# A change to a kernel

A Trainium2 kernel in raw Bass. Each change is traced through the code before it is run; then its result is given, and at the end why.

## The inputs

From the reference program:

~~~python
kernel_name = 'mk_adaln_d1_jaxref_r4_1bcd97'
_drawn_inputs = setup_inputs
def setup_inputs(seed: int=0):
    np.random.seed(seed)
    _w = jnp.asarray
    def _L0_attn_setup():
        import jax, jax.numpy as jnp
        import numpy as np
        B, T, K, H = (2, 512, 256, 16)
        key = jax.random.key(seed)
        ks = jax.random.split(key, 9)
        sc = 0.02
        return {'x': jax.random.normal(ks[0], (B, T, K), dtype=jnp.float32), 'Wq_w': jax.random.normal(ks[1], (K, K), dtype=jnp.float32) * sc, 'Wq_b': jax.random.normal(ks[2], (K,), dtype=jnp.float32) * sc, 'Wk_w': jax.random.normal(ks[3], (K, K), dtype=jnp.float32) * sc, 'Wk_b': jax.random.normal(ks[4], (K,), dtype=jnp.float32) * sc, 'Wv_w': jax.random.normal(ks[5], (K, K), dtype=jnp.float32) * sc, 'Wv_b': jax.random.normal(ks[6], (K,), dtype=jnp.float32) * sc, 'Wo_w': jax.random.normal(ks[7], (K, K), dtype=jnp.float32) * sc, 'Wo_b': jax.random.normal(ks[8], (K,), dtype=jnp.float32) * sc}
    _L0_attn_in = _L0_attn_setup()
    def _L0_ffn_setup():
        import jax, jax.numpy as jnp
        import numpy as np
        E = 8
        K = 2
        D = 256
        B, N = (4, 1024)
        DC = 128
        key = jax.random.key(seed)
        ks = jax.random.split(key, 6)
        x = jax.random.normal(ks[0], (B, N, D), jnp.float32)
        cond = jax.random.normal(ks[1], (B, N, DC), jnp.float32)
        mask = jnp.ones((B, N), jnp.float32)
        W_shared = jax.random.normal(ks[2], (D, D), jnp.float32) * 0.02
        W_expert = jax.random.normal(ks[3], (D, D), jnp.float32) * 0.02
        W_gate = jax.random.normal(ks[4], (D, E - 1), jnp.float32) * 0.02
        bias = jnp.zeros((D,), jnp.float32)
        return dict(x=x, cond=cond, mask=mask, W_shared=W_shared, W_expert=W_expert, W_gate=W_gate, bias=bias)
    _L0_ffn_in = _L0_ffn_setup()
    _L0_c = _w((lambda *s: np.random.randn(*s).astype(np.float32) * 0.05)(4, 256))
    _L0_wmod = _w((lambda *s: np.random.randn(*s).astype(np.float32) * 0.05)(256, 6 * 256) * 256 ** (-0.5))
    _d = {'L0_attn_x': _L0_attn_in['x'], 'L0_attn_Wq_w': _L0_attn_in['Wq_w'], 'L0_attn_Wq_b': _L0_attn_in['Wq_b'], 'L0_attn_Wk_w': _L0_attn_in['Wk_w'], 'L0_attn_Wk_b': _L0_attn_in['Wk_b'], 'L0_attn_Wv_w': _L0_attn_in['Wv_w'], 'L0_attn_Wv_b': _L0_attn_in['Wv_b'], 'L0_attn_Wo_w': _L0_attn_in['Wo_w'], 'L0_attn_Wo_b': _L0_attn_in['Wo_b'], 'L0_ffn_cond': _L0_ffn_in['cond'], 'L0_ffn_mask': _L0_ffn_in['mask'], 'L0_ffn_W_shared': _L0_ffn_in['W_shared'], 'L0_ffn_W_expert': _L0_ffn_in['W_expert'], 'L0_ffn_W_gate': _L0_ffn_in['W_gate'], 'L0_ffn_bias': _L0_ffn_in['bias'], 'L0_c': _L0_c, 'L0_wmod': _L0_wmod}
    _x0 = _d['L0_attn_x']
    _d['L0_attn_x'] = jax.random.normal(jax.random.fold_in(jax.random.key(seed), 1), (4, 1024, 256), dtype=_x0.dtype)
    del _x0
    return _d
def setup_inputs(seed=0):
    import zlib
    import numpy as np
    out = dict(_drawn_inputs(seed))
    spreads = {'L0_ffn_bias': (0.0, 0.31)}
    factors = {'L0_attn_Wq_w': 8.0,
     'L0_attn_Wq_b': 8.0,
     'L0_attn_Wk_w': 8.0,
     'L0_attn_Wk_b': 8.0,
     'L0_attn_Wv_w': 8.0,
     'L0_attn_Wv_b': 8.0,
     'L0_attn_Wo_w': 8.0,
     'L0_attn_Wo_b': 8.0,
     'L0_ffn_W_gate': 8.0}
    for name, (base, spread) in spreads.items():
        noise = np.random.default_rng([zlib.crc32(name.encode()), seed]).standard_normal(out[name].shape)
        drawn = base * np.exp(spread * noise) if base else spread * noise
        out[name] = jnp.asarray(drawn.astype(out[name].dtype))
    for name, factor in factors.items():
        out[name] = (out[name] * factor).astype(out[name].dtype)
    return out
~~~

## The kernel

This version passes the check below. Parts that the changes do not touch are left out, as marked.

~~~python
from contextlib import ExitStack
import concourse.bass as bass
from concourse import mybir
from concourse.alu_op_type import AluOpType as ALU
ACT = mybir.ActivationFunctionType
AX = mybir.AxisListType
F32 = mybir.dt.float32
BF16 = mybir.dt.bfloat16
P = 128
B, T, D = 4, 1024, 256
H, DH = 16, 16
NB = T // P
KT = D // P
CH = 512
NC = T // CH
HG = 4
NG = H // HG
E_GATE = 7
# ... lines 19 to 22 left out
Q_PARTS = (0, 0, 1, 1, 0, 2)
K_PARTS = (0, 1, 0, 1, 2, 0)
ROWS = DH * len(Q_PARTS)
MROWS = 3
MOD_SA, MOD_CA, MOD_GA, MOD_SB, MOD_CB, MOD_GB = range(6)
# ... lines 28 to 38 left out
def units():
    out = []
    for c in range(NC):
        for j in range((c + 1) * CH // P):
            first = max(c * CH, j * P)
            out.append((c, j, first, (c + 1) * CH - first, j * P >= c * CH))
    return out
MAX_TILES = max_tiles()
UNITS = units()
NMT, NU = len(MAX_TILES), len(UNITS)
NEXP = 2 * NU
NDIAG = sum(u[4] for u in UNITS)
# ... lines 51 to 57 stand in the diff
        for c in range(NC):
            if (t, c) != (NG - 1, NC - 1):
                at.append((NU * t + CHUNK_END[c] + 2, ("turn", t, c)))
    at += [(WINDOWS[t][1], ("m", t)) for t in range(1, NG)]
    return at
def tiles_of_last():
    at = [(0, ("turn", NG - 1, NC - 1))]
# ... lines 65 to 70 left out
def tiles_of_next():
    at = [(22 + i // 2, ("h", 0, i)) for i in range(4)]
# ... lines 73 to 75 left out
def local_of_last():
    at = [(10, ("aggregate", 1))] + [(11, ("normalise", 1, i)) for i in range(2)]
    at += [(13 + i // 2, ("bias", 1, i)) for i in range(NB)]
    at += [(15, ("gate_soft",)), (16, ("gate_top", 0)), (16, ("gate_top", 1)), (17, ("gate_top", 2)),
           (17, ("gate_top", 3))]
    return at
# ... lines 82 to 88 stand in the diff
def max_tiles_by_unit(last):
    by_unit = [[] for _ in range(NSU)]
    for t, (u0, u1) in WINDOWS.items():
        if t == 0 and last:
# ... lines 93 to 107 left out
def step_plan(kind):
# ... lines 109 to 117 left out
    plan = []
    for u in range(NSU):
# ... lines 120 to 122 left out
        if u:
            own.append((0.7, ("weigh", (u - 1) // NU, (u - 1) % NU)))
        plan += [x for at, x in sorted(own + beside, key=lambda y: y[0])]
        plan += [("split_max", t) for t, w in WINDOWS.items() if ("score", t, NMT - 1) in scores[u]]
    plan.append(("weigh", NG - 1, NU - 1))
# ... lines 128 to 140 stand in the diff
        plan += [("on", i)] if i < NB else []
        plan += [("wo", i - 1)] if i else []
# ... lines 143 to 149 stand in the diff
        self.index = {x: n for n, x in enumerate(self.order)}
        self.all, self.act = len(self.order), sum(x[0] in ON_ACT for x in self.order)
        self.dve = self.all - self.act
    def taken(self, tile):
        upto = self.order[:self.index[tile] + 1]
        on_act = tile[0] in ON_ACT
        return on_act, sum((x[0] in ON_ACT) == on_act for x in upto)
START, END = start_plan(), end_plan()
STEPS = {kind: step_plan(kind) for kind in ("first", "middle", "last")}
TILES = {"start": Tiles(START), "end": Tiles(END), **{k: Tiles(p) for k, p in STEPS.items()}}
def counts_before(kind, b):
    start, first, middle, last = (TILES[k] for k in ("start", "first", "middle", "last"))
    def count(what):
        n = {"start": 0, "first": what(start)}
        n["middle"] = (b - 1) * what(middle) + what(start) + what(first)
        n["last"] = (B - 2) * what(middle) + what(start) + what(first)
        n["end"] = n["last"] + what(last)
        return n[kind]
    if kind != "middle":
        b = 1
    return count(lambda t: t.all), count(lambda t: t.act), count(lambda t: t.dve)
def adaln_block(nc, x, wq_t, wk_t, wv_t, wo_t, ws_t, we_t, wgate, bq, bk, bv, bo, bf, c_t, wmod, out):
    with ExitStack() as ctx:
        def sb(name, shape, dt=F32):
            return ctx.enter_context(nc.sbuf_tensor(name, shape, dt))
        def pb(name, shape, dt=F32):
            return ctx.enter_context(nc.psum_tensor(name, shape, dt))
        def sem(name):
            return ctx.enter_context(nc.semaphore(name))
# ... lines 179 to 182 left out
        def after(n):
            return n + 1
# ... lines 185 to 187 left out
        wo = sb("wo", [P, KT, D])
# ... lines 189 to 192 left out
        bqk = sb("bqk", [P, 2, KT])
        bv_bc = sb("bv_bc", [P, D])
        bob_bc = sb("bob_bc", [P, 2, D])
        gate_bc = sb("gate_bc", [P, B, 2, D])
        gbias = sb("gbias", [P, 2, D])
        modc = sb("modc", [P, 6, KT, B])
        ct = sb("ct", [P, KT, B])
        ect = sb("ect", [P, KT, B])
        silu = sb("silu", [P, KT, B])
        grow = sb("grow", [B, 2 * D])
        sel = sb("sel", [B, B, P])
# ... lines 204 to 208 left out
        xn = sb("xn", [P, NB, D])
        ht = sb("ht", [P, KT, T])
        stats = sb("stats", [P, NB, 6])
        mv = sb("mv", [P, NB, 2])
# ... lines 213 to 219 stand in the diff
        v = sb("v", [P, NB, H, DH + 1])
        qs = [sb(f"qs{t}", [ROWS + MROWS, HG, T], BF16) for t in range(NG)]
        ks = [sb(f"ks{t}", [ROWS + MROWS, HG, T], BF16) for t in range(NG)]
        mpart = sb("mpart", [P, HG, NB, 2])
        mx = sb("mx", [P, HG * NB])
        mrest = sb("mrest", [P, HG * NB])
# ... lines 226 to 231 stand in the diff
        ont = sb("ont", [P, 2, KT, P])
        x1 = sb("x1", [P, NB, D])
        logit = sb("logit", [P, NB, 8])
        lmax = sb("lmax", [P, NB])
        lexp = sb("lexp", [P, NB, 8])
        lsum = sb("lsum", [P, NB])
        score = sb("score", [P, NB, 8])
# ... lines 239 to 243 left out
        ps_t = [pb(f"ps_t{i}", [P, 2, CH]) for i in range(2)]
        work = [ps_t[i // 2][:, i % 2, :] for i in range(4)]
        ps_m = [pb(f"ps_m{i}", [P, CH]) for i in range(2)]
        ps_o = pb("ps_o", [P, CH])
# ... lines 248 to 253 stand in the diff
        c_exp = sem("c_exp")
        silu_step = sem("silu_step")
# ... lines 256 to 263 stand in the diff
        tile_mm = counted_sem("tile_mm")
        tile_act = counted_sem("tile_act")
        tile_dve = counted_sem("tile_dve")
# ... lines 267 to 270 left out
        p1_ready = counted_sem("p1_ready")
# ... lines 272 to 274 left out
        parts_stored = [counted_sem(f"parts_stored{i}") for i in range(KT)]
        stack_loaded = [counted_sem(f"stack_loaded{t}") for t in range(NG)]
        mrow_loaded = [counted_sem(f"mrow_loaded{t}") for t in range(NG)]
# ... lines 278 to 285 left out
        pv_done = counted_sem("pv_done")
        po_evac = counted_sem("po_evac")
        rec_ready = counted_sem("rec_ready")
        x1_biased = counted_sem("x1_biased")
        x1b_ready = counted_sem("x1b_ready")
        g_step = counted_sem("g_step")
# ... lines 292 to 298 stand in the diff
        def apart(engine):
            engine.nop(nofuse=True)
        def tile_wait(engine, kind, b, tile):
            engine.wait_ge(tile_mm, after(counts_before(kind, b)[0] + TILES[kind].index[tile] + 1))
        def bank_of(kind, tile):
            return work[TILES[kind].index[tile] % 4] if kind in ("start", "end") else ps_x[:, :]
# ... lines 305 to 317 left out
        def _(sp):
            def at_batch(b):
                return bass.ds(b, 1)
            def load_x(b, dst, loaded):
                sp.dma_start(dst[:, :, :], xv[at_batch(b)].rearrange("o p n d -> (o p) n d")).then_inc(loaded, 16)
# ... lines 323 to 341 left out
            def taken(kind, b, tile):
                sp.wait_ge(tile_dve, after(counts_before(kind, b)[2] + TILES[kind].taken(tile)[1]))
# ... lines 344 to 354 left out
            def part(kind, b):
# ... lines 356 to 371 left out
                if kind != "last":
                    sp.wait_ge(xn_ready[0], after(NB * this + NB))
# ... lines 374 to 378 left out
                if kind != "first":
                    store_out(kind, b, last, 1)
                    sp.wait_ge(out_stored, after(32 * this))
# ... lines 382 to 388 left out
                load_rows(kind, b, this, 3)
                if kind != "last":
                    store_parts(next_, 1)
# ... lines 392 to 410 stand in the diff
                sp.wait_ge(parts_stored[mt], after(96 * B))
        @block.gpsimd
        def _(pool):
            def consts():
                pool.memset(ident[:, :], 0.0).then_inc(pool_const, 1)
                pool.memset(ident_b[:, :], 0.0).then_inc(pool_const, 1)
                pool.memset(mask_b[:, :], 0.0).then_inc(pool_const, 1)
                pool.memset(sel[:, :, :], 0.0).then_inc(pool_const, 1)
                pool.memset(nhalf[:, :], -0.5).then_inc(pool_const, 1)
                pool.wait_ge(pool_const, 5)
                for m in (ident, ident_b):
                    pool.affine_select(out=m[:, :], in_=m[:, :], compare_op=ALU.not_equal, fill=1.0, base=0,
                                       pattern=[[-1, P]], channel_multiplier=1).then_inc(pool_const, 1)
                pool.affine_select(out=mask_b[:, :], in_=mask_b[:, :], compare_op=ALU.is_ge, fill=MASKED,
# ... lines 425 to 435 stand in the diff
                    for e, g in enumerate((ga, gb)):
                        pool.tensor_tensor(gbias[:, e:e + 1, :], bob_bc[:, e:e + 1, :], g,
                                           ALU.mult).then_inc(gbias_ready, 1)
                elif piece == 1:
                    for k in range(KT):
                        pool.tensor_tensor(wo_g[:, k:k + 1, :], wo[:, k:k + 1, :], ga, ALU.mult).then_inc(w_scaled, 1)
# ... lines 442 to 452 left out
            def add_bias(b, which, i):
                if which == 0 and i == 0:
                    pool.wait_ge(x1_loaded, after(16 * b + 16))
                    pool.wait_ge(gbias_ready, after(2 * b + 2))
                elif which == 1 and i == 0:
# ... lines 458 to 466 stand in the diff
            def third_part(b, n):
                mt, which, c = n // 4, n // 2 % 2, n % 2
                pool.wait_ge(p2_ready, after(8 * b + n + 1))
                pool.tensor_tensor(parts[:, which, 2, c * CH:(c + 1) * CH], rest[:, n % 2, :],
                                   parts[:, which, 1, c * CH:(c + 1) * CH], ALU.subtract).then_inc(p3_ready, 1)
            def mask_diagonal(b, t, u):
                pool.wait_ge(exp_done, after(NEXP * (NG * b + t) + 2 * u + 2))
                pr = probs[u % NP_BUF][:, :, 0:P]
                apart(pool)
                pool.affine_select(out=pr, in_=pr, compare_op=ALU.is_ge, fill=0.0, base=0,
                                   pattern=[[0, HG], [1, P]], channel_multiplier=-1).then_inc(diag_done, 1)
            def part(kind, b):
                nxt = 0 if kind == "start" else b + 1
                for what, *arg in plan_of(kind):
                    if what == "attend" and UNITS[arg[1]][4] and arg[2] == 1:
                        mask_diagonal(b, *arg[:2])
                    elif what == "aggregate":
                        s, = arg
                        rstd_of(s, b - 1 if s else nxt)
                    elif what == "scale":
                        scale_weights(kind, b, *arg)
# ... lines 488 to 500 stand in the diff
            def modulate(kind, b, batch, s, i):
                shift, scale = (MOD_SB, MOD_CB) if s else (MOD_SA, MOD_CA)
                k, ch = i // 2, i % 2
                tile_wait(act, kind, b, ("h", s, i))
                apart(act)
                act.activation(ht[:, k, ch * CH:(ch + 1) * CH], bank_of(kind, ("h", s, i)), ACT.Identity,
# ... lines 507 to 517 stand in the diff
                    act.wait_ge(pv_done, after(NSU * b + NU * t + u - NP_BUF + 1))
                act.wait_ge(st_mm, after(NEXP * (NG * b + t) + 2 * u + pr + 1))
                act.activation(probs[u % NP_BUF][:, 2 * pr:2 * pr + 2, 0:width], ps_t[pr][:, :, 0:width],
                               ACT.Exp, scale=SCORE_SCALE).then_inc(exp_done, 1)
            def part(kind, b):
                nxt = 0 if kind == "start" else b + 1
# ... lines 524 to 531 stand in the diff
                    elif what == "on":
                        i, = arg
                        tile_wait(act, kind, b, ("on", i))
                        act.activation(ont[:, i % 2, :, :],
                                       bank_of(kind, ("on", i))[:, 0:D].rearrange("p (k n) -> p k n", k=KT),
                                       ACT.Copy).then_inc(tile_act, 1)
# ... lines 538 to 546 stand in the diff
            def spread(a, n):
                return a[:, :].rearrange("p (i o) -> p i o", o=1).to_broadcast([P, NB, n])
            def statistics(s, src, i):
                dve.bn_stats(stats[:, i, :], src[:, i, :]).then_inc(ln_stats[s], 1)
# ... lines 551 to 555 left out
            def normalise(kind, b, s, half, batch, src):
                dve.wait_ge(ln_rstd[s], after(2 * batch + 2))
                before = counts_before(kind, b)[0]
                if kind in ("middle", "last") and s == 0:
                    before = before + TILES[kind].index[("h", 1, 3)] + 1
                if kind != "start":
                    dve.wait_ge(tile_mm, after(before))
# ... lines 563 to 577 stand in the diff
                dve.tensor_copy(parts[:, which, 1, c * CH:(c + 1) * CH],
                                rest[:, n % 2, :]).then_inc(p2_ready, 1)
            def values(kind, b, n):
                tile_wait(dve, kind, b, ("v", n))
# ... lines 582 to 594 left out
            def split_maxima(b, t):
                g = score_group(b, t)
                dve.wait_ge(s_red, after(NMT * g + NMT))
# ... lines 598 to 607 left out
                dve.tensor_tensor(m3[:, 2, :], mrest[:, :], m3[:, 1, :], ALU.subtract).then_inc(m3_ready, 1)
            def maxima_rows(kind, b, t):
                tile_wait(dve, kind, b, ("m", t))
                if kind != "start":
# ... lines 612 to 620 stand in the diff
                dve.reciprocal(rec[:, :, :].rearrange("p k h -> p (k h)"),
                               bank.rearrange("p (n r) -> p n r", r=2 * DH)[:, :, DH]).then_inc(rec_ready, 1)
                dve.wait_ge(rec_ready, after(NC * (NG * batch + t) + c + 1))
                k = CH // P
                for j in range(k):
                    ins = dve.tensor_tensor(on[:, k * c + j, HG * t:HG * t + HG, :],
                                            bank[:, j * P:(j + 1) * P].rearrange("p (h r) -> p h r", h=HG)[:, :, 0:DH],
                                            rec[:, j, :].rearrange("p (h o) -> p h o", o=1).to_broadcast([P, HG, DH]),
                                            ALU.mult)
                ins.then_inc(tile_dve, 1)
            def output(kind, b, batch, i):
                tile_wait(dve, kind, b, ("wo", i))
                if i == 0:
                    dve.wait_ge(x1_biased, after(NB * batch + NB))
                dve.tensor_tensor(x1[:, i, :], bank_of(kind, ("wo", i))[:, 0:D], x1[:, i, :],
                                  ALU.add).then_inc(tile_dve, 1)
                dve.wait_ge(tile_dve, after(counts_before(kind, b)[2] + TILES[kind].taken(("wo", i))[1]))
                statistics(1, x1, i)
            def linker(batch, done):
                step = [done]
                def link(ins):
                    step[0] += 1
                    ins.then_inc(g_step, 1)
                    dve.wait_ge(g_step, after(G_STEPS * batch + step[0]))
                return link
            def take_logits(kind, b):
                tile_wait(dve, kind, b, ("gate",))
# ... lines 648 to 650 left out
            def gate_softmax(kind, b, batch):
                link = linker(batch, 0)
                dve.wait_ge(tile_dve, after(counts_before(kind, b)[2] + TILES[kind].taken(("gate",))[1]))
                link(dve.tensor_reduce(lmax[:, :], logit[:, :, :], AX.X, ALU.max))
                dve.tensor_tensor(lexp[:, :, :], logit[:, :, :], spread(lmax, 8), ALU.subtract).then_inc(g_step, 2)
            def gate_top(batch, piece):
                link = linker(batch, (3, 6, 6 + NB // 2, 6 + NB)[piece])
                if piece == 0:
# ... lines 659 to 661 left out
                    dve.tensor_tensor(score[:, :, :], lexp[:, :, :], spread(lsum, 8), ALU.mult).then_inc(g_step, 1)
                elif piece in (1, 2):
                    dve.wait_ge(g_step, after(G_STEPS * batch + 6))
                    apart(dve)
                    for i in range((piece - 1) * NB // 2, piece * NB // 2):
                        dve.max(top8[:, i, :], score[:, i, :]).then_inc(g_step, 1)
# ... lines 668 to 673 left out
            def finish(kind, b, batch, i):
                if i == 0:
                    dve.wait_ge(x1b_ready, after(NB * batch + NB))
                tile_wait(dve, kind, b, ("ffn", i))
                bank = bank_of(kind, ("ffn", i))
                dve.scalar_tensor_tensor(out=y[:, i % 2, :], in0=bank[:, D:2 * D], scalar=wsum[:, i:i + 1],
# ... lines 680 to 692 stand in the diff
                dve.wait_ge(mod_step, 1)
                for m in (MOD_CA, MOD_CB):
                    dve.tensor_scalar(modc[:, m, :, :], modc[:, m, :, :], 1.0, None, ALU.add).then_inc(mod_step, 1)
                dve.tensor_copy(grow[:, :], ps_o[0:B, :]).then_inc(mod_step, 1)
                dve.wait_ge(mod_step, 4)
                dve.tensor_scalar(gsign, grow[:, :], 0.0, 2.0, ALU.is_ge, ALU.mult).then_inc(mod_step, 1)
                dve.scalar_tensor_tensor(out=gabs, in0=grow[:, :], scalar=-1.0, in1=grow[:, :],
                                         op0=ALU.mult, op1=ALU.max).then_inc(mod_step, 1)
                dve.wait_ge(mod_step, 6)
                dve.tensor_scalar(gabs, gabs, GATE_FLOOR, None, ALU.max).then_inc(mod_step, 1)
# ... lines 703 to 713 stand in the diff
                for what, *arg in plan_of(kind):
                    if what == "score":
                        maximum(-1 if kind == "start" else b, arg[0], arg[1])
                    elif what == "split_max":
# ... lines 718 to 728 stand in the diff
                        turn(kind, b, last if tuple(arg) == (NG - 1, NC - 1) else b, *arg)
                    elif what == "wo":
                        output(kind, b, last, *arg)
                    elif what == "aggregate":
# ... lines 733 to 736 left out
                    elif what == "stats":
                        i, = arg
                        if i == 0:
                            dve.wait_ge(x_loaded, after(16 * nxt + 16))
# ... lines 741 to 743 left out
                    elif what == "gate_soft":
                        gate_softmax(kind, b, last)
                    elif what == "gate_top":
# ... lines 747 to 763 stand in the diff
            def claim(kind, b, tile):
                tiles = TILES[kind]
                n = tiles.index[tile] - (4 if kind in ("start", "end") else 1)
                if n >= 0:
                    on_act, count = tiles.taken(tiles.order[n])
                    before = counts_before(kind, b)
                    pe.wait_ge(tile_act if on_act else tile_dve, after(before[1 if on_act else 2] + count))
                return bank_of(kind, tile)
            def taken(kind, b, tile):
                on_act, count = TILES[kind].taken(tile)
                before = counts_before(kind, b)
                pe.wait_ge(tile_act if on_act else tile_dve, after(before[1 if on_act else 2] + count))
            def values(kind, b, n):
                bank = claim(kind, b, ("v", n))
                for i in range(2):
                    blk = 2 * n + i
                    for k in range(KT):
                        mm = pe.matmul(bank[:, i * D:(i + 1) * D], ht[:, k, blk * P:(blk + 1) * P],
                                       wv[:, k, :], start=(k == 0), stop=(k == KT - 1))
                mm.then_inc(tile_mm, 1)
            def turn(kind, b, batch, t, c):
                bank = claim(kind, b, ("turn", t, c))
                pe.wait_ge(po_evac, after(NC * (NG * batch + t) + c + 1))
                for j in range(CH // P):
                    mm = pe.transpose(bank[:, j * P:(j + 1) * P], ot[:, c, j * P:(j + 1) * P], ident[:, :])
                mm.then_inc(tile_mm, 1)
            def features(kind, b, i):
                bank = claim(kind, b, ("on", i))
                if kind == "end":
                    taken(kind, b, ("turn", NG - 1, NC - 1))
                for k in range(KT):
                    mm = pe.transpose(bank[:, k * P:(k + 1) * P],
                                      on[:, i, 8 * k:8 * k + 8, :].rearrange("p h d -> p (h d)"), ident[:, :])
                mm.then_inc(tile_mm, 1)
            def project_out(kind, b, batch, i):
                bank = claim(kind, b, ("wo", i))
# ... lines 800 to 803 left out
                for k in range(KT):
                    mm = pe.matmul(bank[:, 0:D], ont[:, i % 2, k, :], wo_g[:, k, :],
                                   start=(k == 0), stop=(k == KT - 1))
                mm.then_inc(tile_mm, 1)
            def transpose_h(kind, b, s, batch, i):
                bank = claim(kind, b, ("h", s, i))
# ... lines 810 to 814 left out
            def gate_logits(kind, b):
# ... lines 816 to 818 left out
                for i in range(NB):
                    for k in range(KT):
                        mm = pe.matmul(bank[:, 8 * i:8 * i + E_GATE], ht[:, k, i * P:(i + 1) * P], wg[:, k, :],
                                       start=(k == 0), stop=(k == KT - 1))
                mm.then_inc(tile_mm, 1)
            def ffn(kind, b, i):
                bank = claim(kind, b, ("ffn", i))
                for k in range(KT):
                    mm = pe.matmul(bank, ht[:, k, i * P:(i + 1) * P], wse_g[:, k, :],
                                   start=(k == 0), stop=(k == KT - 1))
                mm.then_inc(tile_mm, 1)
            def project_qk(kind, b, n):
                mt, which, c = n // 4, n // 2 % 2, n % 2
                bank = claim(kind, b, ("qk", n))
                if kind == "start":
                    taken(kind, b, ("h", 0, 3))
                for k in range(KT):
                    mm = pe.matmul(bank, (wq, wk)[which][:, k, mt * P:(mt + 1) * P],
                                   ht[:, k, c * CH:(c + 1) * CH], start=(k == 0), stop=(k == KT - 1))
                mm.then_inc(tile_mm, 1)
            def scores(b, t, k):
# ... lines 840 to 844 left out
                pe.wait_ge(s_red, after(NMT * g + max(k - 1, 0)))
                for h in range(heads):
# ... lines 847 to 849 left out
                    mm = pe.matmul(o, qs[t][0:ROWS, hh, i * P:(i + 1) * P], ks[t][0:ROWS, hh, key0:key0 + keys],
                                   start=True, stop=not diagonal)
                    if diagonal:
                        mm = pe.matmul(o[:, keys - P:keys], ident_b[:, :], mask_b[:, :], start=False, stop=True)
                mm.then_inc(s_mm, 1)
            def transpose_maxima(kind, b, t):
                bank = claim(kind, b, ("m", t))[:, 0:P // 2].bitcast(BF16)
                g = score_group(-1 if kind == "start" else b, t)
                pe.wait_ge(m3_ready, after(g + 1))
                pe.transpose(bank[0:MROWS * HG * NB, :], m3[:, :, :].rearrange("p r n -> p (r n)"),
                             ident_b[:, :]).then_inc(tile_mm, 1)
            def scores_t(kind, b, t, u, pr):
                c, j, first, width, diagonal = UNITS[u]
# ... lines 863 to 869 stand in the diff
                    pe.wait_ge(exp_done, after(NEXP * NG * b + e - 1))
                for h in range(2):
                    hh = 2 * pr + h
                    mm = pe.matmul(ps_t[pr][:, h, 0:width], ks[t][0:ROWS + MROWS, hh, j * P:(j + 1) * P],
                                   qs[t][0:ROWS + MROWS, hh, first:first + width], start=True, stop=True)
                mm.then_inc(st_mm, 1)
            def weigh_values(kind, b, t, u):
                c, j, first, width, diagonal = UNITS[u]
                last = u + 1 == NU or UNITS[u + 1][0] != c
                pe.wait_ge(exp_done, after(NEXP * (NG * b + t) + 2 * u + 2))
                if diagonal:
                    pe.wait_ge(diag_done, after(NDIAG * (NG * b + t) + sum(x[4] for x in UNITS[:u + 1])))
                if t == 0 and j % 2 == 0:
                    taken(kind, b, ("v", j // 2))
                if j == 0:
                    pe.wait_ge(po_evac, after(NC * (NG * b + t) + c))
                for hh in range(HG):
# ... lines 887 to 897 stand in the diff
                    elif what == "score":
                        scores(-1 if kind == "start" else b, *arg)
                    elif what == "m":
# ... lines 901 to 912 left out
                    elif what == "gate":
                        gate_logits(kind, b)
                    elif what == "ffn":
# ... lines 916 to 938 stand in the diff
           L0_ffn_W_gate, L0_ffn_bias, L0_c, L0_wmod):
    import numpy as np
    import concourse.bacc as bacc
# ... lines 942 to 963 left out
~~~

## The check

Each version is built for the chip and then run in the instruction-level simulator with its race detector on. The run must end, and the outputs must be finite and agree with the reference within bounds. A version can fail by a data race, a semaphore race, a deadlock, NaN or inf, wrong values, a read of memory that it has not written, or a refusal by the build. The simulator fills memory that was never written with NaN and refuses most reads of bytes that still belong to an earlier tile.

## Change 1, to the kernel above

~~~diff
--- before.py
+++ after.py
@@ -51,7 +51,7 @@
 NP_BUF = 3
 CHUNK_END = [sum(u[0] <= c for u in UNITS) for c in range(NC)]
 NSU = NG * NU
-ON_ACT = ("on", "h", "qk")
+ON_ACT = ("on", "h", "qk", "bc")
 def tiles_of_batch():
     at = [(n if n < 2 else 2 * n, ("v", n)) for n in range(NB // 2)]
     for t in range(NG):
@@ -82,7 +82,7 @@
 def local_of_next():
     at = [(12 + i // 2, ("stats", i)) for i in range(NB)]
     at += [(18, ("aggregate", 0))] + [(20 + i, ("normalise", 0, i)) for i in range(2)]
-    at += [(25 + n + 4 * (n // 4), ("first_part", n)) for n in range(8)]
+    at += [(25 + n + 4 * (n // 4), ("rest", n)) for n in range(8)]
     at += [(26 + n + 4 * (n // 4), ("second_part", n)) for n in range(8)]
     return at
 WINDOWS = {1: (0, 9), 2: (9, 20), 3: (20, 32), 0: (34, NSU - 3)}
@@ -128,13 +128,14 @@
     return plan
 def start_plan():
     plan = [("stats", i) for i in range(NB)] + [("aggregate", 0), ("normalise", 0, 0), ("normalise", 0, 1)]
-    plan += [("h", 0, i) for i in range(4)]
+    plan += [("h", 0, i) for i in range(4)] + [("modulation",)]
     for n in range(10):
         plan += [("qk", n)] if n < 8 else []
-        parts = [("first_part", n - 1)] if 1 <= n <= 8 else []
-        parts += [("second_part", n - 2)] if n >= 2 else []
-        plan += parts[::-1] if n == 5 else parts
-    return plan + [("score", 0, k) for k in range(NMT)] + [("split_max", 0), ("m", 0)]
+        plan += [("second_part", n - 2)] if n >= 2 else []
+        plan += [("rest", n - 1)] if 1 <= n <= 8 else []
+    for k in range(NMT):
+        plan += [("score", 0, k)] + [("bc", k // 6 - 1)] * (k % 6 == 0 and 1 <= k // 6 <= B)
+    return plan + [("split_max", 0), ("m", 0)]
 def end_plan():
     plan = [("turn", NG - 1, NC - 1)]
     for i in range(NB + 1):
@@ -143,7 +144,7 @@
     plan += [("aggregate", 1), ("normalise", 1, 0), ("normalise", 1, 1)] + [("bias", 1, i) for i in range(NB)]
     plan += [("h", 1, i) for i in range(4)]
     return plan + [("gate",), ("gate_soft",)] + [("gate_top", i) for i in range(4)] + [("ffn", i) for i in range(NB)]
-TILE_KINDS = ("v", "turn", "on", "wo", "h", "gate", "ffn", "qk", "m")
+TILE_KINDS = ("v", "turn", "on", "wo", "h", "gate", "ffn", "qk", "m", "bc")
 class Tiles:
     def __init__(self, plan):
         self.order = [x for x in plan if x[0] in TILE_KINDS]
@@ -213,7 +214,6 @@
         ve = sb("ve", [P, NB])
         rstd = sb("rstd", [P, NB])
         stage = sb("stage", [P, 2, CH])
-        gsign, gabs = stage[0:B, 0, :], stage[0:B, 1, :]
         rest = sb("rest", [P, 2, CH])
         parts = sb("parts", [P, 2, 3, T], BF16)
         wm = parts[:, :, :, :].rearrange("p w r n -> p (w r n)").bitcast(F32).rearrange("p (k n) -> p k n", k=KT)
@@ -226,6 +226,7 @@
         m3 = sb("m3", [P, MROWS, HG * NB], BF16)
         mrow = sb("mrow", [MROWS * HG * NB, P], BF16)
         probs = [sb(f"probs{i}", [P, HG, CH]) for i in range(NP_BUF)]
+        gsign, gabs = probs[0][0:B, 0, :], probs[0][0:B, 1, :]
         ot = sb("ot", [P, 2, CH])
         rec = sb("rec", [P, CH // P, HG])
         on = sb("on", [P, NB, H, DH])
@@ -248,6 +249,8 @@
         ps_x = pb("ps_x", [P, CH])
         scratch = nc.dram_tensor("parts_scratch", [B, 2, 3, D, T], BF16, kind="Internal").ap()
         w_loaded = sem("w_loaded")
+        c_loaded = sem("c_loaded")
+        wm_loaded = sem("wm_loaded")
         x_loaded = counted_sem("x_loaded")
         pool_const = sem("pool_const")
         dve_const = sem("dve_const")
@@ -256,8 +259,6 @@
         mod_mm = sem("mod_mm")
         mod_step = sem("mod_step")
         gate_ready = sem("gate_ready")
-        bc_mm = sem("bc_mm")
-        bc_evac = sem("bc_evac")
         gbias_ready = counted_sem("gbias_ready")
         w_scaled = counted_sem("w_scaled")
         x1_loaded = counted_sem("x1_loaded")
@@ -292,7 +293,7 @@
         g_exp = counted_sem("g_exp")
         y_ready = counted_sem("y_ready")
         out_stored = counted_sem("out_stored")
-        N_WLOADS = 14
+        N_WLOADS = 12
         G_STEPS = 6 + NB + 4
         xv = x.rearrange("b (n p) d -> b p n d", p=P)
         ov = out.rearrange("b (n p) d -> b p n d", p=P)
@@ -392,19 +393,19 @@
                     load_stacks(next_, 2, True)
                     load_rows(kind, b, next_, 0)
             sp.dma_start(xs[:, :, :], xv[0]).then_inc(x_loaded, 16)
+            sp.dma_start(ct[:, :, :], c_t.rearrange("(k p) n -> p k n", p=P)).then_inc(c_loaded, 16)
             for s in counted:
                 sp.sem_inc(s, 1)
+            sp.dma_start(wm[:, :, :], wmod.rearrange("(k p) n -> p k n", p=P)).then_inc(wm_loaded, 16)
+            sp.dma_start(bqk[:, 0, :], bq).then_inc(w_loaded, 16)
+            sp.dma_start(bqk[:, 1, :], bk).then_inc(w_loaded, 16)
             for dst, src in ((wq, wq_t), (wk, wk_t), (wv, wv_t), (wo, wo_t)):
                 sp.dma_start(dst[:, :, :], src.rearrange("(k p) n -> p k n", p=P)).then_inc(w_loaded, 16)
             sp.dma_start(wse[:, :, 0:D], ws_t.rearrange("(k p) n -> p k n", p=P)).then_inc(w_loaded, 16)
             sp.dma_start(wse[:, :, D:2 * D], we_t.rearrange("(k p) n -> p k n", p=P)).then_inc(w_loaded, 16)
             sp.dma_start(wg[:, :, :], wgate.rearrange("(k p) n -> p k n", p=P)).then_inc(w_loaded, 16)
-            sp.dma_start(bqk[:, 0, :], bq).then_inc(w_loaded, 16)
-            sp.dma_start(bqk[:, 1, :], bk).then_inc(w_loaded, 16)
             for dst, src in ((bv_bc[:, :], bv), (bob_bc[:, 0, :], bo), (bob_bc[:, 1, :], bf)):
                 sp.dma_start(dst, src.to_broadcast([P, D])).then_inc(w_loaded, 16)
-            sp.dma_start(ct[:, :, :], c_t.rearrange("(k p) n -> p k n", p=P)).then_inc(w_loaded, 16)
-            sp.dma_start(wm[:, :, :], wmod.rearrange("(k p) n -> p k n", p=P)).then_inc(w_loaded, 16)
             steps(sp, part)
             sp.wait_ge(out_stored, after(2 * 16 * B))
             for mt in range(KT):
@@ -425,11 +426,17 @@
                                    base=0, pattern=[[-1, P]], channel_multiplier=1).then_inc(pool_const, 1)
                 pool.affine_select(out=sel[:, :, :], in_=sel[:, :, :], compare_op=ALU.not_equal, fill=1.0,
                                    base=0, pattern=[[-1, B], [0, P]], channel_multiplier=1).then_inc(pool_const, 1)
+                for n, t in enumerate((2, 3)):
+                    pool.wait_ge(pool_const, 9 + n)
+                    pool.memset(ks[t][ROWS:ROWS + MROWS, :, :], 1.0).then_inc(pool_const, 1)
             def scale_weights(kind, b, piece):
                 ga = gate_bc[:, bass.ds(b, 1), 0, :]
                 gb = gate_bc[:, bass.ds(b, 1), 1, :]
                 if piece == 0:
-                    if kind != "first":
+                    if kind == "first":
+                        pool.wait_ge(w_loaded, 16 * N_WLOADS)
+                        pool.wait_ge(tile_act, after(TILES["start"].taken(("bc", B - 1))[1]))
+                    else:
                         pool.wait_ge(tile_dve, after(counts_before(kind, b)[2] + TILES[kind].taken(("ffn", NB - 1))[1]))
                         pool.wait_ge(x1b_ready, after(NB * b))
                         apart(pool)
@@ -458,9 +465,10 @@
                     pool.wait_ge(xn_ready[1], after(NB * b + NB))
                 pool.tensor_tensor(x1[:, i, :], x1[:, i, :], gbias[:, which, :],
                                    ALU.add).then_inc(x1b_ready if which else x1_biased, 1)
-            def rest_of(b, n):
+            def rest_of(kind, step, b, n):
                 mt, which, c = n // 4, n // 2 % 2, n % 2
                 pool.wait_ge(p1_ready, after(8 * b + n + 1))
+                pool.wait_ge(tile_act, after(counts_before(kind, step)[1] + TILES[kind].taken(("qk", n))[1]))
                 pool.wait_ge(p3_ready, after(8 * b + max(n - 1, 0)))
                 pool.tensor_tensor(rest[:, n % 2, :], stage[:, n % 2, :],
                                    parts[:, which, 0, c * CH:(c + 1) * CH], ALU.subtract).then_inc(r_ready, 1)
@@ -488,13 +496,12 @@
                     elif what == "bias":
                         which, i = arg
                         add_bias(b - 1 if which else b, which, i)
-                    elif what == "first_part":
-                        rest_of(nxt, *arg)
+                    elif what == "rest":
+                        rest_of(kind, b, nxt, *arg)
                     elif what == "second_part":
                         third_part(nxt, *arg)
             consts()
-            pool.wait_ge(bc_evac, B + 1)
-            pool.wait_ge(w_loaded, 16 * N_WLOADS)
+            pool.wait_ge(pool_const, 11)
             steps(pool, part)
         @block.scalar
         def _(act):
@@ -507,11 +514,23 @@
                                bias=modc[:, shift, k, bass.ds(batch, 1)],
                                scale=modc[:, scale, k, bass.ds(batch, 1)]).then_inc(tile_act, 1)
             def stage_qk(kind, b, batch, n):
-                mt, which = n // 4, n // 2 % 2
+                mt, which, c = n // 4, n // 2 % 2, n % 2
+                if n == 4:
+                    act.wait_ge(parts_stored[0], after(96 * batch + 96))
+                elif n == 0 and kind != "start":
+                    act.wait_ge(parts_stored[1], after(96 * batch))
+                elif n == 0:
+                    act.wait_ge(w_loaded, 16 * N_WLOADS)
                 tile_wait(act, kind, b, ("qk", n))
+                bank = bank_of(kind, ("qk", n))
+                act.activation(parts[:, which, 0, c * CH:(c + 1) * CH], bank, ACT.Identity,
+                               bias=bqk[:, which, mt:mt + 1]).then_inc(p1_ready, 1)
                 act.wait_ge(r_ready, after(8 * batch + max(n - 1, 0)))
-                act.activation(stage[:, n % 2, :], bank_of(kind, ("qk", n)), ACT.Identity,
+                act.activation(stage[:, n % 2, :], bank, ACT.Identity,
                                bias=bqk[:, which, mt:mt + 1]).then_inc(tile_act, 1)
+            def chunk_out(b, t, c):
+                act.wait_ge(pv_done, after(NU * (NG * b + t) + CHUNK_END[c]))
+                act.activation(ot[:, c, :], ps_o[:, :], ACT.Copy).then_inc(po_evac, 1)
             def exps(kind, b, t, u, pr):
                 width = UNITS[u][3]
                 if pr == 0 and not (kind == "first" and NU * t + u < NP_BUF):
@@ -524,8 +543,19 @@
                 for what, *arg in plan_of(kind):
                     if what == "attend":
                         exps(kind, b, *arg)
+                    elif what == "weigh":
+                        t, u = arg
+                        for c in range(NC):
+                            if u + 1 == CHUNK_END[c]:
+                                chunk_out(b, t, c)
+                    elif what == "bc":
+                        tile_wait(act, kind, b, (what, *arg))
+                        act.activation(gate_bc[:, arg[0], :, :].rearrange("p a d -> p (a d)"),
+                                       bank_of(kind, (what, *arg)), ACT.Copy).then_inc(tile_act, 1)
                     elif what == "h":
                         s, i = arg
+                        if kind == "start" and i == 0:
+                            act.wait_ge(mod_step, 3)
                         modulate(kind, b, b - 1 if s else nxt, s, i)
                     elif what == "qk":
                         stage_qk(kind, b, nxt, *arg)
@@ -538,9 +568,8 @@
                     elif what == "gate_soft":
                         act.wait_ge(g_step, after(G_STEPS * (b - 1) + 3))
                         act.activation(lexp[:, :, :], lexp[:, :, :], ACT.Exp).then_inc(g_exp, 1)
-            act.wait_ge(w_loaded, 16 * N_WLOADS)
+            act.wait_ge(c_loaded, 16)
             act.activation(ect[:, :, :], ct[:, :, :], ACT.Exp, scale=-1.0).then_inc(c_exp, 1)
-            act.wait_ge(mod_step, 3)
             steps(act, part)
         @block.vector
         def _(dve):
@@ -563,15 +592,6 @@
                 for i in range(half * NB // 2, (half + 1) * NB // 2):
                     dve.tensor_scalar(xn[:, i, :], src[:, i, :], mv[:, i, 0:1], rstd[:, i:i + 1],
                                       ALU.subtract, ALU.mult).then_inc(xn_ready[s], 1)
-            def first_part(kind, b, batch, n):
-                mt, which, c = n // 4, n // 2 % 2, n % 2
-                if n == 4:
-                    dve.wait_ge(parts_stored[0], after(96 * batch + 96))
-                elif n == 0 and kind != "start":
-                    dve.wait_ge(parts_stored[1], after(96 * batch))
-                dve.wait_ge(tile_act, after(counts_before(kind, b)[1] + TILES[kind].taken(("qk", n))[1]))
-                dve.tensor_copy(parts[:, which, 0, c * CH:(c + 1) * CH],
-                                stage[:, n % 2, :]).then_inc(p1_ready, 1)
             def second_part(batch, n):
                 mt, which, c = n // 4, n // 2 % 2, n % 2
                 dve.wait_ge(r_ready, after(8 * batch + n + 1))
@@ -612,9 +632,6 @@
                     dve.wait_ge(mrow_loaded[(t - 1) % NG], after(48 * b + 48))
                 bank = bank_of(kind, ("m", t))[:, 0:P // 2].bitcast(BF16)
                 dve.tensor_copy(mrow[:, :], bank[0:MROWS * HG * NB, :]).then_inc(tile_dve, 1)
-            def chunk_out(b, t, c):
-                dve.wait_ge(pv_done, after(NU * (NG * b + t) + CHUNK_END[c]))
-                dve.tensor_copy(ot[:, c, :], ps_o[:, :]).then_inc(po_evac, 1)
             def turn(kind, b, batch, t, c):
                 tile_wait(dve, kind, b, ("turn", t, c))
                 bank = bank_of(kind, ("turn", t, c))
@@ -680,13 +697,14 @@
                                          in1=x1[:, i, :], op0=ALU.mult, op1=ALU.add).then_inc(y_ready, 1)
                 dve.wait_ge(y_ready, after(NB * batch + i + 1))
                 dve.tensor_tensor(x1[:, i, :], bank[:, 0:D], y[:, i % 2, :], ALU.add).then_inc(tile_dve, 1)
-            def modulation():
+            def silu_of_c():
                 dve.wait_ge(c_exp, 1)
                 dve.tensor_scalar(ect[:, :, :], ect[:, :, :], 1.0, None, ALU.add).then_inc(silu_step, 1)
                 dve.wait_ge(silu_step, 1)
                 dve.reciprocal(ect[:, :, :], ect[:, :, :]).then_inc(silu_step, 1)
                 dve.wait_ge(silu_step, 2)
                 dve.tensor_tensor(silu[:, :, :], ct[:, :, :], ect[:, :, :], ALU.mult).then_inc(silu_step, 1)
+            def modulation():
                 dve.wait_ge(mod_mm, 2)
                 dve.tensor_copy(modc[:, :, :, :].rearrange("p m k b -> p (m k b)"),
                                 ps_x[:, 0:6 * KT * B]).then_inc(mod_step, 1)
@@ -703,11 +721,8 @@
                 dve.wait_ge(mod_step, 7)
                 dve.scalar_tensor_tensor(out=grow[:, :], in0=gsign, scalar=-1.0, in1=gabs,
                                          op0=ALU.add, op1=ALU.mult).then_inc(gate_ready, 1)
-                dve.wait_ge(gate_ready, 1)
-                dve.memset(ps_o[:, :], 0.0).then_inc(bc_evac, 1)
-                for b in range(B):
-                    dve.wait_ge(bc_mm, b + 1)
-                    dve.tensor_copy(gate_bc[:, b, :, :].rearrange("p a d -> p (a d)"), work[b]).then_inc(bc_evac, 1)
+                dve.memset(ps_o[:, :], 0.0).then_inc(gate_ready, 1)
+                dve.wait_ge(w_loaded, 16 * N_WLOADS)
             def part(kind, b):
                 nxt = 0 if kind == "start" else b + 1
                 last = b - 1
@@ -718,11 +733,8 @@
                         split_maxima(-1 if kind == "start" else b, *arg)
                     elif what == "m":
                         maxima_rows(kind, b, *arg)
-                    elif what == "weigh":
-                        t, u = arg
-                        for c in range(NC):
-                            if u + 1 == CHUNK_END[c]:
-                                chunk_out(b, t, c)
+                    elif what == "modulation":
+                        modulation()
                     elif what == "v":
                         values(kind, b, *arg)
                     elif what == "turn":
@@ -747,17 +759,15 @@
                         gate_top(last, *arg)
                     elif what == "ffn":
                         finish(kind, b, last, *arg)
-                    elif what == "first_part":
-                        first_part(kind, b, nxt, *arg)
                     elif what == "second_part":
                         second_part(nxt, *arg)
             dve.memset(v[:, :, :, DH:DH + 1], 1.0).then_inc(dve_const, 1)
             dve.memset(mpart[:, :, :, :], MASKED).then_inc(dve_const, 1)
             dve.memset(logit[:, :, :], MASKED).then_inc(dve_const, 1)
-            for t in range(NG):
+            for t in (0, 1):
                 dve.memset(ks[t][ROWS:ROWS + MROWS, :, :], 1.0).then_inc(dve_const, 1)
-            dve.wait_ge(dve_const, 3 + NG)
-            modulation()
+            dve.wait_ge(dve_const, 5)
+            silu_of_c()
             steps(dve, part)
         @block.tensor
         def _(pe):
@@ -863,7 +873,9 @@
                 if u == 0 and pr == 0:
                     pe.wait_ge(mrow_loaded[t], after(48 * b + 48))
                     if kind == "first" and t == 0:
-                        taken("start", 0, ("qk", 7))
+                        taken("start", 0, ("bc", B - 1))
+                        pe.wait_ge(pool_const, 11)
+                        pe.wait_ge(gate_ready, 2)
                         taken("start", 0, ("m", 0))
                 e = NEXP * t + 2 * u + pr
                 if not (kind == "first" and e < 2):
@@ -887,11 +899,33 @@
                     mm = pe.matmul(ps_o[32 * hh:32 * hh + DH + 1, CH - width:CH], v[:, j, HG * t + hh, :],
                                    probs[u % NP_BUF][:, hh, 0:width], start=(j == 0), stop=last)
                 mm.then_inc(pv_done, 1)
+            def modulation():
+                pe.wait_ge(wm_loaded, 16)
+                pe.wait_ge(silu_step, 3)
+                for m in range(6 * KT):
+                    for k in range(KT):
+                        mm = pe.matmul(ps_x[:, m * B:(m + 1) * B], wm[:, k, m * P:(m + 1) * P], silu[:, k, :],
+                                       start=(k == 0), stop=(k == KT - 1))
+                mm.then_inc(mod_mm, 1)
+                for e, m in enumerate((MOD_GA, MOD_GB)):
+                    for k in range(KT):
+                        mm = pe.matmul(ps_o[0:B, e * D:(e + 1) * D], silu[:, k, :], wm[:, k, m * D:(m + 1) * D],
+                                       start=(k == 0), stop=(k == KT - 1))
+                mm.then_inc(mod_mm, 1)
+                pe.wait_ge(w_loaded, 16 * N_WLOADS)
+            def spread_gates(kind, b, batch):
+                bank = claim(kind, b, ("bc", batch))
+                pe.wait_ge(gate_ready, 1)
+                pe.matmul(bank, sel[:, batch, :], grow[:, :], start=True, stop=True).then_inc(tile_mm, 1)
             def part(kind, b):
                 nxt = 0 if kind == "start" else b + 1
                 last = b - 1
                 for what, *arg in plan_of(kind):
-                    if what == "attend":
+                    if what == "modulation":
+                        modulation()
+                    elif what == "bc":
+                        spread_gates(kind, b, *arg)
+                    elif what == "attend":
                         scores_t(kind, b, *arg)
                     elif what == "weigh":
                         weigh_values(kind, b, *arg)
@@ -916,23 +950,7 @@
                         ffn(kind, b, *arg)
                     elif what == "qk":
                         project_qk(kind, b, *arg)
-            pe.wait_ge(w_loaded, 16 * N_WLOADS)
-            pe.wait_ge(silu_step, 3)
-            for m in range(6 * KT):
-                for k in range(KT):
-                    mm = pe.matmul(ps_x[:, m * B:(m + 1) * B], wm[:, k, m * P:(m + 1) * P], silu[:, k, :],
-                                   start=(k == 0), stop=(k == KT - 1))
-            mm.then_inc(mod_mm, 1)
-            for e, m in enumerate((MOD_GA, MOD_GB)):
-                for k in range(KT):
-                    mm = pe.matmul(ps_o[0:B, e * D:(e + 1) * D], silu[:, k, :], wm[:, k, m * D:(m + 1) * D],
-                                   start=(k == 0), stop=(k == KT - 1))
-            mm.then_inc(mod_mm, 1)
-            pe.wait_ge(gate_ready, 1)
             pe.wait_ge(pool_const, 9)
-            for b in range(B):
-                pe.matmul(work[b], sel[:, b, :], grow[:, :], start=True, stop=True).then_inc(bc_mm, 1)
-            pe.wait_ge(bc_evac, B + 1)
             steps(pe, part)
 def kernel(L0_attn_x, L0_attn_Wq_w, L0_attn_Wq_b, L0_attn_Wk_w, L0_attn_Wk_b, L0_attn_Wv_w, L0_attn_Wv_b,
            L0_attn_Wo_w, L0_attn_Wo_b, L0_ffn_cond, L0_ffn_mask, L0_ffn_W_shared, L0_ffn_W_expert,
~~~

### Trace

1. Hunks in order.
 - `ON_ACT`, `TILE_KINDS`: gain `"bc"`. `first_part` becomes `rest` in the plans.
 - `start_plan`: gains `("modulation",)` after the four `h` tiles, and `("bc", 0..3)` among the scores. `second_part` now precedes `rest`.
 - `gsign`, `gabs`: move from `stage` to `probs[0]`.
 - Semaphores: `c_loaded` and `wm_loaded` appear, `bc_mm` and `bc_evac` go. `N_WLOADS` is 12. The SP loads are reordered.
 - Pool: memsets `ks[2]`, `ks[3]` rows 96:99; waits in `scale_weights`; an extra wait in `rest_of`; start barriers dropped.
 - Scalar: `stage_qk` also writes `parts[.., 0, ..]`; takes over `chunk_out` and the `gate_bc` copies.
 - Vector: loses `first_part`, `chunk_out` and the gate copies; modulation splits in two.
 - Tensor: modulation and gate spreading enter the plan; `scores_t` gets new waits.

2. Load counts. `w_loaded` now gets bqk 2, wq/wk/wv/wo 4, ws/we 2, wg 1, biases 3, which is 12. `ct` is read by Scalar after `c_loaded` 16, and by Vector after `c_exp`, which follows it. `wm` is read after `wm_loaded` 16. `bqk` is read first in `stage_qk` n=0 of start, behind `w_loaded`. Vector waits for it after modulation, before `values`. PE waits for it at the end of `modulation`, before `qk`. Pool waits in piece 0 of `first`. Each reader has a wait.

3. Start tiles: h 0-3 are indices 0-3, qk 0-7 are 4-11, bc 0-3 are 12-15, m is 16. Does `("bc", 3)` exist? It needs k=24, so NMT of at least 25. `max_tiles` is left out, but a score tile fits in `ps_m`, 512 columns. Four heads over eight causal blocks make 4·128·36 = 18432 columns, at least 36 tiles. It exists.

4. Banks in start. bc 0 uses `work[0]` and claims index 8, qk 4; bc 3 uses `work[3]` and claims qk 7. The m tile uses `work[0]` and claims bc 0. All those claims are on `tile_act`. The first `scores_t` waits for bc 3 (all the Scalar tiles) and m. Both halves of `ps_t` are free by then.

5. `wm` is a view of `parts`. Can `parts[.., 0, ..]` be overwritten while PE still reads `wm`? Scalar writes it after `tile_wait(act, kind, b, ("qk", n))`. PE issues qk 0 after the modulation matmuls, and the Trainium skill's TensorE page says matmuls start and end in program order. The Vector write of part 1 follows `r_ready`, and the Pool write of part 2 follows `p2_ready`. Both come behind that Scalar write. Closed.

6. `ps_x` and `ps_o`. PE writes both in modulation, and Vector reads both after `mod_mm` 2. Then `grow` raises `gate_ready` to 1 and the memset of `ps_o` raises it to 2, in order on one engine. The memset follows `dve.wait_ge(mod_step, 4)`, which covers the read of `ps_o`. The first `v` tile on `ps_x` has no claim, but PE has already passed `gate_ready` 1 in `spread_gates`. The first `weigh` follows `pe.wait_ge(gate_ready, 2)`.

7. `gsign` in `probs[0][0:B, 0, :]` is [4, 512] fp32, like `grow`. The first exp into `probs[0]` has no `pv_done` wait. It waits for `st_mm`, whose PE matmul waited for `gate_ready` 2, after the last read of `gsign`. Closed.

8. Start order. PE: h 0-3 with no claims, then modulation. Vector: silu, stats, normalise, then modulation. Scalar: h 0 waits `mod_step` 3, which the copy and two adds deliver. No cycle: PE modulation needs SP's loads and `silu_step` 3, raised before the plan. The Pool barrier `pool_const` 11 is 5 memsets, 4 selects (9) and 2 memsets (11). The memsets at 9 and 10 wait first, so PE's wait for 9 means exactly the selects. `ks[2]` and `ks[3]` are covered by PE's wait for 11; `ks[0]` and `ks[1]` by `dve_const` 5 before silu.

9. The qk pipeline. For n=0 Scalar writes part 0 (`p1_ready` 1), then `stage[0]` (`tile_act`). Pool `rest` 0 waits both. Scalar n=2 waits `r_ready` 1, so `rest` 0 has left `stage[0]`. n=7 waits `r_ready` 6, which is `rest` 5. The bank is read twice, but only the second read raises `tile_act`, and Scalar is FIFO.
 `rest` m waits p3 count m-1, which is the third part m-2. In the start plan that stands in iteration m, before `rest` m in iteration m+1.

10. Does n=4 hang in start? Scalar waits for 96 on `parts_stored[0]`, which needs the third part 3. That is in iteration 5, now before `rest` 4, and needs `rest` 3 from iteration 4. `rest` 3 needs qk 3 and the third part 1, which stands in iteration 3. It proceeds; with the reverse order Pool would block on `rest` 4. In the steps, the second part 3 stands at 29 and `rest` 4 at 33. The unit of qk 4 and the SP lines of `store_parts(next_, 0)` are left out. The printed SP order has `store_parts(next_, 1)` after `load_rows(kind, b, this, 3)`, so nothing printed shows a cycle.

11. Waits lost with Vector's `first_part`: `parts_stored` at n=0 and n=4, now taken by Scalar before its write of `parts`, and `tile_act`, now waited for in Pool's `rest_of`. Vector's write of part 1 follows `r_ready`, Pool, `p1_ready` and Scalar, so it inherits them. Rounding PSUM plus bias straight to bf16 gives the same value as rounding the fp32 `stage`.

12. `chunk_out` on Scalar. Formerly Vector's own `turn` stood between two writes of `ot[:, c, :]`. What now keeps PE's turn (t, c) ahead of the copy for (t+1, c)? With NU=12 and CHUNK_END = [4, 12], turn (0, 0) is at 6, while the copy (1, 0) waits for pv count 16. PE issues the turn's transposes before those matmuls and completes in order, so `pv_done` implies them. Turn (3, 1) runs at 0 of the next step, before copy (0, 1) at pv count 12. `ps_o` is rewritten only after PE's `po_evac` wait at j=0.
 Liveness: Scalar's copy waits for the PE `weigh` at the same plan place, whose exps stand earlier. No cycle.

13. Did Vector rely on `pv_done` for `v`? The next batch's `values` waits for `tile_mm` of `v`, issued after the last `weigh` of the old batch. Closed by PE order.

14. `gate_bc`. Scalar copies [P, 512] per batch. Pool piece 0 of `first` waits `tile_act` through bc 3: h 4, qk 8, bc 4, that is 16, plus one. `sel` is ready by `pool_const` 9. `counts_before` takes the new tiles from the same lists, so later counts shift together.

15. Legality: Scalar reads PSUM and writes bf16 or fp32 to SBUF; Pool touches only SBUF; the memset starts at partition 96. The names `rest`, `modulation` and `bc` each have handlers on the engines that act on them. `p1_ready` and `po_evac` each have one engine raising them.

16. Weighing. The riskiest new access is Scalar's write of `parts` over `wm`, closed by `tile_wait(act, kind, b, ("qk", n))` behind in-order matmuls. Next is the `ot` overwrite, closed by the `pv_done` wait in `chunk_out`. What remains is a hang through the unseen places of qk 4 and the SP stores. The forecast is a pass.

Verdict before the run: it passes the check (chance of passing: 88 in 100).

### Result

The version failed with a semaphore race.

~~~text
SemaphoreRace: DVE (I-2834) waits for semaphore $117 ln0_stats >= 2, which can be met by SP (I-61) (incremented it to 1), DVE (I-2825) (incremented it to 2) and also by DVE (I-2825) (incremented it to 2), DVE (I-2826) (incremented it to 3), DVE (I-2827) (incremented it to 4), DVE (I-2828) (incremented it to 5), DVE (I-2829) (incremented it to 6), DVE (I-2830) (incremented it to 7), DVE (I-2831) (incremented it to 8), DVE (I-2832) (incremented it to 9): on hardware the wait may pass after either.
~~~

## Trying a fix

The message pairs two ways for DVE I-2834 to see `ln0_stats` at 2: the SP increment I-61 plus the first Vector increment I-2825, or Vector increments alone, the eight I-2825 to I-2832. I-61 is one of `sp.sem_inc(s, 1)`, and the wait is likely the aggregate's `after(1)`, 2. Before the change, Vector's `modulation()` stood ahead of the steps, behind PE's wait for `w_loaded`, whose loads SP issued after the whole loop. Now Vector starts after `silu_of_c`, ordered by `c_exp` and `c_loaded`, but the `ct` load stands before the loop. Its `x_loaded` wait covers only that semaphore's own increment. Vector needs an order behind the counted increments that its waits count. Moving the `ct` load below the loop gives it that order for all counted semaphores, which a wait at the statistics alone would not.

~~~diff
--- before.py
+++ after.py
@@ -394,7 +394,7 @@
                     load_rows(kind, b, next_, 0)
             sp.dma_start(xs[:, :, :], xv[0]).then_inc(x_loaded, 16)
-            sp.dma_start(ct[:, :, :], c_t.rearrange("(k p) n -> p k n", p=P)).then_inc(c_loaded, 16)
             for s in counted:
                 sp.sem_inc(s, 1)
+            sp.dma_start(ct[:, :, :], c_t.rearrange("(k p) n -> p k n", p=P)).then_inc(c_loaded, 16)
             sp.dma_start(wm[:, :, :], wmod.rearrange("(k p) n -> p k n", p=P)).then_inc(wm_loaded, 16)
             sp.dma_start(bqk[:, 0, :], bq).then_inc(w_loaded, 16)
~~~

`c_loaded` at 16 now implies every counted increment. Scalar waits for it first, and Vector waits for `c_exp` before its first statistic. Pool and PE likely meet their first counted semaphores through Vector's, in left-out lines of `rstd_of` and `transpose_h`. No count or space changes, and SP waits for nothing between the moved lines, so no hang comes in. The remaining risk is a second fault hidden by this early stop, such as the order of qk 4 and the stores. Chance of passing: 82 in 100.

The patched version failed with a data race.

~~~text
RaceCondition: Single-core race (core 0)
WRITE(rec) without proper synchronization with prior op READ(rec) which is DVE instruction #1231, but this WRITE is only synchronized with DVE instructions through #1230.
Prior Instruction I-5117 : DVE TensorTensor wait:S[rec_ready]>=32 out=[dt.float32@on_set+192:[[2048, 128], [1, 64]]] in=[dt.float32@ps_x_set:[[512, 128], [32, 4], [1, 16]], dt.float32@rec_set:[[16, 128], [1, 4], [0, 16]]] op=AluOpType.mult 
Current Instruction I-5122 : DVE Reciprocal wait:S[tile_mm]>=204 out=[dt.float32@rec_set:[[16, 128], [1, 16]]] in=[dt.float32@ps_t0_set+16:[[1024, 128], [32, 16]]]  update:S[rec_ready]++1
~~~

### A second try, on top of the first

The `ln0_stats` race is gone; a second fault now shows. I-5117 waits for `rec_ready` 32: `after(31)`, with 31 = 2·(4·3+3)+0+1, so it is the j=0 multiply of turn (3, 0) of batch 3, reading `rec`. I-5122 rewrites `rec` in the end plan's turn (3, 1), whose bank is `work[0]`. Vector waits only for `tile_mm` there. Tile index 0 in `end` makes `claim` compute -4 and skip its wait, leaving PE `po_evac`. The change moved `chunk_out` to Scalar; before, Vector raised `po_evac` after those multiplies, which ordered them through PE. Turns inside a step normally get their order from the `ps_x` claims. Vector must wait for its earlier tiles before this reciprocal. `counts_before("end", b)[2]` counts them all, turn (3, 0) included.

~~~diff
--- before.py
+++ after.py
@@ -634,4 +634,6 @@
                 dve.tensor_copy(mrow[:, :], bank[0:MROWS * HG * NB, :]).then_inc(tile_dve, 1)
             def turn(kind, b, batch, t, c):
+                if kind == "end":
+                    dve.wait_ge(tile_dve, after(counts_before(kind, b)[2]))
                 tile_wait(dve, kind, b, ("turn", t, c))
                 bank = bank_of(kind, ("turn", t, c))
~~~

The last multiply of turn (3, 0) raises `tile_dve`, so the new wait puts every read of `rec` before the reciprocal. It counts only increments that stand earlier on Vector itself, so it cannot hang, and no later increment exists before it. The middle steps already ran clean up to this point. What may remain is another buffer in the end plan that relied on the moved copy, or wrong values, neither reached by this run. Chance of passing: 86 in 100.

The patched version passed the check.

The run confirms that both races are gone and that the outputs agree; the patched version was not run on a chip. The patch cures both faults. It gives up issuing `ct` ahead of the increments. The wait's place in the aggregate, and the path by which Pool and PE follow the increments, rest on left-out lines. "Only increments that stand earlier on Vector" omits SP's initial one.

## Why change 1 failed

The first message shows two sets of increments that can meet one wait. An increment that a wait did not count, but that could stand in for one that it counted, must be ordered after the wait, or after the increments that the wait counted. If Vector's increments alone meet this wait, SP's is ordered after neither. Before the change, PE's wait for `w_loaded`, reached by Vector through `mod_mm`, put SP's loop first.

By the code's arithmetic a chip would not be harmed at that wait. Apart from SP, `bn_stats` is its only source in the printed lines, so a count reached without SP means one more finished statistic than needed, and a late SP increment only delays. That is not run on a chip.

The second fault has its own rule, also from a message: a write over a buffer must be ordered after its last read, on the same engine too. `rec` is one buffer for both chunks. The wait for `rec_ready` inside `turn` orders the reciprocal before its own multiplies, and not the multiplies before the next reciprocal. That order ran through Vector's raise of `po_evac`, PE's wait for it in `turn`, and `tile_mm`. Once Scalar raised `po_evac`, the path no longer passed through Vector.

The trace in hindsight. Step 2 is where the first fault was missed: "`ct` is read by Scalar after `c_loaded` 16, and by Vector after `c_exp`, which follows it." It checked who had loaded the data and closed with "Each reader has a wait". It never asked what else the old wait had ordered.

Before the change Scalar held `act.wait_ge(w_loaded, 16 * N_WLOADS)` ahead of `c_exp`, behind 14 loads that followed the `sem_inc` loop. The diff prints the `c_loaded` line immediately above `for s in counted:`, which shows the lost order. Step 8 walked the start order of PE, Vector, Scalar and Pool without SP.

Step 12 missed the second fault. It asked what keeps `ot` safe once `chunk_out` is on Scalar, and not what else Vector's `po_evac` had ordered. Step 13 asked that of `pv_done` for `v` alone. Printed lines were enough: `rec` has no slot per chunk, and `claim` has no wait for the first tile of `end_plan`, `("turn", NG - 1, NC - 1)`.

Step 15 checked for a single raiser on `p1_ready` and `po_evac`, although SP raises each counted semaphore too. The recounted figures (12 loads, at least 36 tiles, `CHUNK_END` of [4, 12], `pool_const` 11) hold.

To carry over. When a start-up wait is narrowed, a load is moved or an increment changes engine, list everything the old wait or increment ordered, not just its data. Here a wait on a counted semaphore that other increments alone could meet must follow SP's initial `sem_inc`, and each rewrite of `rec` must follow the multiplies that read it.
